# Rescheduling of the side steps in the per-block plan tables for the first and the odd batches

A Trainium2 kernel in raw Bass, reviewed for correctness before it was run.

## The reference

~~~python
import numpy as np
import jax
import jax.numpy as jnp
def _softmax(x, axis=-1):
    return jax.nn.softmax(x, axis=axis)
def _gelu(x):
    return jax.nn.gelu(x, approximate=True)
def _silu(x):
    return jax.nn.silu(x)
def _sigmoid(x):
    return jax.nn.sigmoid(x)
def _layernorm(x, axis=-1, eps=1e-05):
    m = jnp.mean(x, axis=axis, keepdims=True)
    v = jnp.var(x, axis=axis, keepdims=True)
    return (x - m) / jnp.sqrt(v + eps)
def _scatter_add(tgt, idx, src, axis=0):
    return tgt.at[idx].add(src)
def _segment_sum(src, seg, n):
    return jax.ops.segment_sum(src, seg, n)
kernel_name = 'mk_pixart_seq_d1_seqx_r4_8f379d'
def setup_inputs(seed: int=0):
    np.random.seed(seed)
    _w = jnp.asarray
    def _rec_inputs():
        import jax
        import jax.numpy as jnp
        _rk = jax.random.key(seed)
        x = -0.0003929 + 0.9999 * jax.random.normal(jax.random.fold_in(_rk, 1), (8, 512, 256), jnp.float32)
        _lenS = 512 - jax.random.randint(jax.random.fold_in(_rk, 7), (8,), 0, max(1, 512 // 4) + 1, jnp.int32)
        _lenS2 = 64 - jax.random.randint(jax.random.fold_in(_rk, 8), (8,), 0, max(1, 64 // 4) + 1, jnp.int32)
        cond_1024 = 0.00782532 + 1.00527 * jax.random.normal(jax.random.fold_in(_rk, 11), (8, 256), jnp.float32)
        _ctx_1024P = jax.random.normal(jax.random.fold_in(_rk, 12), (8, 16, 256), jnp.float32)
        _ctx_1024c = jax.random.dirichlet(jax.random.fold_in(_rk, 512), 0.3 * jnp.ones((16,), jnp.float32), (8, 64))
        _ctx_1024t = jnp.einsum('bsk,bkd->bsd', _ctx_1024c, _ctx_1024P)
        _ctx_1024t = _ctx_1024t * jax.lax.rsqrt(jnp.mean(jnp.square(_ctx_1024t)) + 1e-12) * 0.953939
        ctx_1024 = -0.000761806 + 0.999296 * (_ctx_1024t + 0.3 * jax.random.normal(jax.random.fold_in(_rk, 612), (8, 64, 256), jnp.float32))
        return (x, cond_1024, ctx_1024)
    x, cond_1024, ctx_1024 = _rec_inputs()
    def _L0_xcond_setup():
        import jax, jax.numpy as jnp
        import numpy as np
        H = 256
        RH = 2 * H
        E = 3
        B, T, P = (8, 512, 64)
        LN_EPS = 1e-05
        def _layer_norm(x, gamma, beta):
            mu = jnp.mean(x, axis=-1, keepdims=True)
            var = jnp.mean(jnp.square(x - mu), axis=-1, keepdims=True)
            return (x - mu) * jax.lax.rsqrt(var + LN_EPS) * gamma + beta
        key = jax.random.key(seed)
        ks = jax.random.split(key, 24)
        s = lambda fan_in: 1.0 / np.sqrt(fan_in)
        inp = {'mix_hidden_states': jax.random.normal(ks[0], (B, T, H), jnp.float32), 'global_anchor': jax.random.normal(ks[1], (B, H), jnp.float32), 'prototype_bank': jax.random.normal(ks[2], (B, P, H), jnp.float32), 'ln_gamma': jnp.ones((H,), jnp.float32), 'ln_beta': jnp.zeros((H,), jnp.float32), 'Wq': jax.random.normal(ks[3], (H, H), jnp.float32) * s(H), 'Wk': jax.random.normal(ks[4], (H, H), jnp.float32) * s(H), 'Wv': jax.random.normal(ks[5], (H, H), jnp.float32) * s(H), 'router_W': jax.random.normal(ks[6], (3 * H, E), jnp.float32) * s(3 * H), 'router_b': jnp.zeros((E,), jnp.float32), 'e_w1': jax.random.normal(ks[7], (E, 3 * H, RH), jnp.float32) * s(3 * H), 'e_b1': jnp.zeros((E, RH), jnp.float32), 'e_w2': jax.random.normal(ks[8], (E, RH, H), jnp.float32) * s(RH), 'e_b2': jnp.zeros((E, H), jnp.float32), 'gate_w1': jax.random.normal(ks[9], (3 * H, H), jnp.float32) * s(3 * H), 'gate_b1': jnp.zeros((H,), jnp.float32), 'gate_w2': jax.random.normal(ks[10], (H, H), jnp.float32) * s(H), 'gate_b2': jnp.zeros((H,), jnp.float32), 'out_w': jax.random.normal(ks[11], (H, H), jnp.float32) * s(H), 'out_b': jnp.zeros((H,), jnp.float32)}
        return inp
    _L0_xcond_all = _L0_xcond_setup()
    _L0_xcond_in = {k: v for k, v in _L0_xcond_all.items() if k in ('ln_gamma', 'ln_beta', 'Wq', 'Wk', 'Wv', 'router_W', 'router_b', 'e_w1', 'e_b1', 'e_w2', 'e_b2', 'gate_w1', 'gate_b1', 'gate_w2', 'gate_b2', 'out_w', 'out_b')}
    del _L0_xcond_all
    return {'x': x, 'cond_1024': cond_1024, 'ctx_1024': ctx_1024, 'L0_xcond_ln_gamma': _L0_xcond_in['ln_gamma'], 'L0_xcond_ln_beta': _L0_xcond_in['ln_beta'], 'L0_xcond_Wq': _L0_xcond_in['Wq'], 'L0_xcond_Wk': _L0_xcond_in['Wk'], 'L0_xcond_Wv': _L0_xcond_in['Wv'], 'L0_xcond_router_W': _L0_xcond_in['router_W'], 'L0_xcond_router_b': _L0_xcond_in['router_b'], 'L0_xcond_e_w1': _L0_xcond_in['e_w1'], 'L0_xcond_e_b1': _L0_xcond_in['e_b1'], 'L0_xcond_e_w2': _L0_xcond_in['e_w2'], 'L0_xcond_e_b2': _L0_xcond_in['e_b2'], 'L0_xcond_gate_w1': _L0_xcond_in['gate_w1'], 'L0_xcond_gate_b1': _L0_xcond_in['gate_b1'], 'L0_xcond_gate_w2': _L0_xcond_in['gate_w2'], 'L0_xcond_gate_b2': _L0_xcond_in['gate_b2'], 'L0_xcond_out_w': _L0_xcond_in['out_w'], 'L0_xcond_out_b': _L0_xcond_in['out_b']}
def reference(x, cond_1024, ctx_1024, L0_xcond_ln_gamma, L0_xcond_ln_beta, L0_xcond_Wq, L0_xcond_Wk, L0_xcond_Wv, L0_xcond_router_W, L0_xcond_router_b, L0_xcond_e_w1, L0_xcond_e_b1, L0_xcond_e_w2, L0_xcond_e_b2, L0_xcond_gate_w1, L0_xcond_gate_b1, L0_xcond_gate_w2, L0_xcond_gate_b2, L0_xcond_out_w, L0_xcond_out_b):
    import jax
    import jax.numpy as jnp
    def _L0_xcond_ref(mix_hidden_states, global_anchor, prototype_bank, ln_gamma, ln_beta, Wq, Wk, Wv, router_W, router_b, e_w1, e_b1, e_w2, e_b2, gate_w1, gate_b1, gate_w2, gate_b2, out_w, out_b):
        import jax, jax.numpy as jnp
        import numpy as np
        H = 256
        RH = 2 * H
        E = 3
        B, T, P = (8, 512, 64)
        LN_EPS = 1e-05
        def _layer_norm(x, gamma, beta):
            mu = jnp.mean(x, axis=-1, keepdims=True)
            var = jnp.mean(jnp.square(x - mu), axis=-1, keepdims=True)
            return (x - mu) * jax.lax.rsqrt(var + LN_EPS) * gamma + beta
        x = mix_hidden_states
        nx = _layer_norm(x, ln_gamma, ln_beta)
        q = nx @ Wq
        k = prototype_bank @ Wk
        v = prototype_bank @ Wv
        scores = jnp.einsum('bth,bph->btp', q, k) * H ** (-0.5)
        weights = jax.nn.softmax(scores, axis=-1)
        evidence = jnp.einsum('btp,bph->bth', weights, v)
        anchor = jnp.broadcast_to(global_anchor[:, None, :], nx.shape)
        combined = jnp.concatenate([nx, evidence, anchor], axis=-1)
        router_logits = combined @ router_W + router_b
        router_probs = jax.nn.softmax(router_logits, axis=-1)
        h = jax.nn.silu(jnp.einsum('btc,ecr->bter', combined, e_w1) + e_b1)
        expert_out = jnp.einsum('bter,erh->bteh', h, e_w2) + e_b2
        routed = jnp.sum(expert_out * router_probs[..., None], axis=-2)
        g = jax.nn.sigmoid(jax.nn.silu(combined @ gate_w1 + gate_b1) @ gate_w2 + gate_b2)
        refined_delta = g * (routed @ out_w + out_b)
        return x + refined_delta
    x = _L0_xcond_ref(x, cond_1024, ctx_1024, L0_xcond_ln_gamma, L0_xcond_ln_beta, L0_xcond_Wq, L0_xcond_Wk, L0_xcond_Wv, L0_xcond_router_W, L0_xcond_router_b, L0_xcond_e_w1, L0_xcond_e_b1, L0_xcond_e_w2, L0_xcond_e_b2, L0_xcond_gate_w1, L0_xcond_gate_b1, L0_xcond_gate_w2, L0_xcond_gate_b2, L0_xcond_out_w, L0_xcond_out_b)
    return x
_drawn_inputs = setup_inputs
def setup_inputs(seed=0):
    import zlib
    import numpy as np
    out = dict(_drawn_inputs(seed))
    spreads = {'L0_xcond_ln_gamma': (1.0, 0.2),
     'L0_xcond_ln_beta': (0.0, 0.622),
     'L0_xcond_router_b': (0.0, 0.8),
     'L0_xcond_e_b1': (0.0, 0.41),
     'L0_xcond_e_b2': (0.0, 0.1),
     'L0_xcond_gate_b1': (0.0, 0.8),
     'L0_xcond_gate_b2': (0.0, 0.8),
     'L0_xcond_out_b': (0.0, 0.1)}
    factors = {}
    for name, (base, spread) in spreads.items():
        noise = np.random.default_rng([zlib.crc32(name.encode()), seed]).standard_normal(out[name].shape)
        drawn = base * np.exp(spread * noise) if base else spread * noise
        out[name] = jnp.asarray(drawn.astype(out[name].dtype))
    for name, factor in factors.items():
        out[name] = (out[name] * factor).astype(out[name].dtype)
    return out
~~~

## The kernel before

This version passed the check below.

Parts that the change does not touch are left out, as marked.

~~~python
from contextlib import ExitStack
import concourse.bass as bass
from concourse import mybir
F32 = mybir.dt.float32
F32R = mybir.dt.float32r
ALU = mybir.AluOpType
ACT = mybir.ActivationFunctionType
AX_X = mybir.AxisListType.X
PART = 128
LN_EPS = 1e-05
SPLIT_PASSES = ((0, 0), (0, 1), (1, 0))
HI, LO = 0, 1
def build(nc, x, cond, ctx, ln_gamma, ln_beta, Wq, Wk, Wv, router_W, router_b,
          e_w1, e_b1, e_w2, e_b2, gate_w1, gate_b1, gate_w2, gate_b2, out_w, out_b, out):
    B, T, H = x.shape
    NP = ctx.shape[1]
    E, _, R = e_w1.shape
    KC = H // PART
    NT = T // PART
    GB = H // PART
    EB = R // PART
    NB = GB + E * EB
    NCOL = NB * PART
    RP = 4
    NPAIR = B // 2
    assert 2 * NP == PART and B * NP == 512 and T == 512 and KC == 2
    FIRST = [0] + [GB + EB * e for e in range(E)]
    COUNT = [GB] + [EB] * E
    COLS = [slice(f * PART, (f + n) * PART) for f, n in zip(FIRST, COUNT)]
    NG = 1 + E
    GROUP_OF = [g for g in range(NG) for _ in range(COUNT[g])]
    STATS_SLOT = 8
    LAG = 2
    SLOTS = B * NB
    EARLY = 2
    es = ExitStack()
    with es:
        def sb(name, shape, dt=F32):
            return es.enter_context(nc.sbuf_tensor(name, shape, dt))
        def sem(name):
            return es.enter_context(nc.semaphore(name))
        XBUFS = 3
        xbuf = sb("xbuf", [PART, XBUFS, NT, H])
        w1n = sb("w1n", [PART, 2, KC, NCOL], F32R)
        VCOL = RP + NCOL
        VCOLS = [slice(RP + c.start if g else 0, RP + c.stop) for g, c in enumerate(COLS)]
        vw_pair = sb("vw_pair", [PART, 2, VCOL], F32R)
        vw = sb("vw", [PART, 2, VCOL], F32R)
        w2 = sb("w2", [PART, 2, E * EB, H], F32R)
        gw2 = sb("gw2", [PART, 2, GB, H], F32R)
        SC = NP + RP
        qkr = sb("qkr", [PART, 2, KC, B, SC], F32R)
        HRING = 3
        h = sb("h", [PART, HRING, 2, T], F32R)
        hf = sb("hf", [PART, 2, T])
        nx = sb("nx", [PART, 2, 2, KC, T], F32R)
        xw = sb("xw", [PART, NT * H])
        xhat = xw[:, :].rearrange("p (t h) -> p t h", t=NT)
        nxf = xw[:, :].rearrange("p (k t) -> p k t", k=KC)
        sm_d = sb("sm_d", [PART, NT, SC])
        sm_e = sb("sm_e", [PART, NT, SC])
        wcat = sb("wcat", [PART, NT, 2, NP], F32R)
        wT = sb("wT", [PART, 2, T], F32R)
        b2o = sb("b2o", [PART, E, H])
        outb_bc = sb("outb_bc", [PART, H])
        gb2_bc = sb("gb2_bc", [PART, H])
        ident = sb("ident", [PART, PART])
        ident_r = sb("ident_r", [PART, PART], F32R)
        ones8 = sb("ones8", [8, PART])
        NROWS = NB + 2 * KC + E * KC + B * KC
        rows = hf[0:NROWS, 0, 0:PART]
        gw2_raw = hf[:, 1, :].rearrange("p (k n) -> p k n", k=GB)
        cols = sb("cols", [PART, NROWS])
        C_B1, C_GAMMA, C_BETA = 0, NB, NB + KC
        C_B2 = C_BETA + KC
        C_COND = C_B2 + E * KC
        zb = sb("zb", [PART, NB, B])
        wr = sb("wr", [PART, 3 * KC, RP])
        rb_bc = sb("rb_bc", [8, E])
        lb = sb("lb", [8, RP])
        lb_diag = sb("lb_diag", [8, B, RP])
        lb_bc = sb("lb_bc", [PART, B, RP])
        stats = sb("stats", [PART, NT, 6])
        mv = sb("mv", [PART, NT, 2])
        ve = sb("ve", [PART, NT])
        rstd = sb("rstd", [PART, NT])
        minus_half = sb("minus_half", [PART, NT])
        red = sb("red", [PART, 3, NT])
        red3 = sb("red3", [PART, 4, NT])
        lgn = sb("lgn", [PART, NT, RP])
        lg = sb("lg", [PART, NT, RP])
        lgd = sb("lgd", [PART, NT, RP])
        lge = sb("lge", [PART, NT, RP])
        ph = sb("ph", [PART, 2, NT, RP])
        raw = ExitStack()
        w1v = raw.enter_context(nc.sbuf_tensor("w1v", [PART, KC, VCOL], F32))
        vT = raw.enter_context(nc.sbuf_tensor("vT", [PART, KC, B * NP], F32))
        STAGES = 3
        stage = raw.enter_context(nc.sbuf_tensor("stage", [PART, STAGES, KC, 512], F32))
        work = raw.enter_context(nc.sbuf_tensor("work", [PART, 5120], F32))
        ctx_raw = work[:, 0:1024].rearrange("p (t h) -> p t h", t=4)
        pT = work[:, 1024:2048].rearrange("p (k n) -> p k n", k=KC)
        wkT = work[:, 2048:2560].rearrange("p (k n) -> p k n", k=KC)
        gT = work[:, 2560:3072].rearrange("p (k n) -> p k n", k=KC)
        wv_raw = work[:, 3072:3584].rearrange("p (k n) -> p k n", k=KC)
        wq_raw = work[:, 3584:4096].rearrange("p (k n) -> p k n", k=KC)
        wk_raw = work[:, 4096:4608].rearrange("p (k n) -> p k n", k=KC)
        wqT = work[:, 4608:5120].rearrange("p (k n) -> p k n", k=KC)
        acc = work[:, 0:1024].rearrange("p (t h) -> p t h", t=NT)
        tg = work[:, 1024:2048].rearrange("p (t h) -> p t h", t=NT)
        bsum = work[:, 2048:3072].rearrange("p (t h) -> p t h", t=NT)
        btmp = work[:, 3072:3584].rearrange("p (i h) -> p i h", i=2)
        ow_raw = work[:, 3584:4096].rearrange("p (k n) -> p k n", k=KC)
        b2_bc = work[:, 4096:4096 + E * KC * PART].rearrange("p (c n) -> p c n", n=PART)
        ewT = work[:, 4096:5120].rearrange("p (k n) -> p k n", k=KC)
        raw.close()
        w1v_lo = sb("w1v_lo", [PART, KC, VCOL], F32R)
        vT_lo = sb("vT_lo", [PART, KC, B * NP], F32R)
        HI_STAGE = (None, 2, 0, 1)
        stage_hi = sb("stage_hi", [PART, STAGES, KC, 512], F32R)
        kept = sb("kept", [PART, 3584])
        work_hi = sb("work_hi", [PART, 5120 - 3584], F32R)
        VGATE = VCOLS[0].stop
        w1v_hi = [work_hi[:, 0:KC * VGATE].rearrange("p (k n) -> p k n", k=KC)] \
            + [stage_hi[:, i, :, :] for i in HI_STAGE[1:]]
        vT_hi = work_hi[:, KC * VGATE:KC * VGATE + KC * (B * NP - PART)] \
            .rearrange("p (k n) -> p k n", k=KC)
        VSPLITS = ("w1v1", "w1v2", "w1v3", "w1v0", "vT")
        VSPLIT = {n: i + 1 for i, n in enumerate(VSPLITS)}
        bank = [es.enter_context(nc.psum_tensor(f"bank{i}", [PART, 512], F32)) for i in range(8)]
        PAIR_BANK = (7, 6, 7, 6)
        FIRST_PAIR_BANK = (3, 4)
        B2_BANK = (6, 5)
        ZBIAS_BANK = (2, 5, 6, 7)
        ZB, AB, MB = (0, 1, 2), (3, 4, 5), (6, 7)
        s_x = [sem(f"s_x{i}") for i in range(XBUFS)]
        s_rows, s_ctx, s_wk, s_wq, s_wv = (sem(n) for n in ("s_rows", "s_ctx", "s_wk", "s_wq", "s_wv"))
        s_wr, s_bc, s_ow, s_gw2 = (sem(n) for n in ("s_wr", "s_bc", "s_ow", "s_gw2"))
        s_w1v = [sem(f"s_w1v{c}") for c in range(NG)]
        s_stage = [sem(f"s_stage{i}") for i in range(STAGES)]
        s_dup = [sem(f"s_dup{c}") for c in range(NG)]
        s_out = sem("s_out")
        s_pool0 = sem("s_pool0")
        s_prep = sem("s_prep")
        s_pv = sem("s_pv")
        s_pa = sem("s_pa")
        s_w1hi, s_w1lo = sem("s_w1hi"), sem("s_w1lo")
        s_gwhi, s_gwlo = sem("s_gwhi"), sem("s_gwlo")
        s_zbc = sem("s_zbc")
        s_zb = sem("s_zb")
        s_b2p, s_b2o = sem("s_b2p"), sem("s_b2o")
        s_vwp, s_phi, s_plo = sem("s_vwp"), sem("s_phi"), sem("s_plo")
        s_vhi, s_vlo = sem("s_vhi"), sem("s_vlo")
        s_ewT, s_ewc = sem("s_ewT"), sem("s_ewc")
        s_fold, s_fhi, s_flo = sem("s_fold"), sem("s_fhi"), sem("s_flo")
        s_ve, s_rstd, s_xhat = sem("s_ve"), sem("s_rstd"), sem("s_xhat")
        s_xT, s_nf, s_nhi, s_nlo = sem("s_xT"), sem("s_nf"), sem("s_nhi"), sem("s_nlo")
        s_sc, s_d, s_e, s_wc, s_wt, s_wT = (sem(n) for n in ("s_sc", "s_d", "s_e", "s_wc", "s_wt", "s_wT"))
        s_lg, s_lgin, s_d3, s_e3, s_ph = (sem(n) for n in ("s_lg", "s_lgin", "s_d3", "s_e3", "s_ph"))
        s_cross, s_s = sem("s_cross"), sem("s_s")
        s_max, s_lgn = sem("s_max"), sem("s_lgn")
        s_z = sem("s_z")
        s_h = sem("s_h")
        s_hlo = sem("s_hlo")
        s_w2 = sem("s_w2")
        s_acc = sem("s_acc")
        s_comb = sem("s_comb")
        s_tg = sem("s_tg")
        s_bs = sem("s_bs")
        s_y = sem("s_y")
        s_o = sem("s_o")
        s_vc, s_gc = sem("s_vc"), sem("s_gc")
        blk = es.enter_context(nc.Block())
        staged = [("n", 0), ("c", 0), ("n", 1), ("c", 1), ("w2", 0), ("n", 2), ("c", 2), ("w2", 1),
                  ("n", 3), ("c", 3), ("w2", 2)]
        assert NG == 4
        def stage_of(kind, g):
            u = staged.index((kind, g))
            return u % STAGES, (s_stage[u % STAGES], 16 * (u // STAGES + 1))
        FIRST_PLAN = {1: ["zb1"], 2: ["ewT0", "split2"], 3: ["fold0"], 4: ["vwp2", "zb2"], 5: ["ewT1"],
                      6: ["xT", "split3"], 7: ["fold1"], 8: ["vwp3", "zb3", "vsplit1"], 9: ["ewT2", "vsplit2"], 10: ["sc"],
                      11: ["fold2"], 12: ["wt", "vsplit3", "vsplit0"], 13: ["lg", "vsplit4"]}
        EVEN_PLAN = {0: ["xT"], 5: ["sc"], 8: ["wt"], 10: ["lg"]}
        ODD_PLAN = {0: ["xT"], 2: ["vwp0"], 3: ["vwp1"], 5: ["sc"], 7: ["vwp2"], 8: ["wt"],  10: ["lg"], 11: ["vwp3"]}
        def plan(engine, b, j, when):
            nxt = b + 1
            at = FIRST_PLAN if b == 0 else ODD_PLAN if b % 2 == 1 else EVEN_PLAN
            steps = []
            for now in at.get(j, ()) if nxt < B else ():
                name = now.rstrip("0123456789")
                n = int(now[len(name):] or 0)
                args, pre, post = {
                    "xT": ((nxt,), {"act": ["nx_hi"], "dve": ["nx_full", "nx_lo"]}, {}),
                    "sc": ((nxt,), {"act": ["exp"], "dve": ["score_max"]}, {"dve": ["weights"]}),
                    "wt": ((nxt,), {"act": ["wT_copy"]}, {}),
                    "lg": ((nxt,), {"act": ["exp_router"], "dve": ["router_max"]}, {"dve": ["router_prob"]}),
                    "vwp": (((b + 1) // 2, n), {"act": ["pair_hi"], "dve": ["pair_lo"]}, {}),
                    "ewT": ((n,), {"act": ["ew_copy"]}, {}),
                    "fold": ((n,), {"act": ["fold_hi"], "dve": ["fold_lo"]}, {}),
                    "zb": ((n,), {"dve": ["z_bias"]}, {}),
                    "split": ((n,), {}, {"act": ["w1_hi"], "dve": ["w1_lo"]}),
                    "vsplit": ((n,), {}, {"act": ["v_hi"], "dve": ["v_lo"]}),
                }[name]
                if engine == "pe":
                    steps += [(name, *args)] if when == "pre" and "split" not in name else []
                else:
                    steps += [(f, *args) for f in (pre if when == "pre" else post).get(engine, [])]
            if when == "post" and engine == "act" and j == GB + LAG:
                steps.append(("gate_tanh", b))
            if when == "post" and engine == "dve":
                if b == 0 and j in (1, 2):
                    steps.append(("stats" if j == 1 else "normalise", 1))
                if b + 2 < B and j in (STATS_SLOT, STATS_SLOT + 2):
                    steps.append(("stats" if j == STATS_SLOT else "normalise", b + 2))
            return steps
        def run_plan(steps, engine, b, j, when):
            for name, *args in plan(engine, b, j, when):
                steps[name](*args)
        PREP = {n: i + 1 for i, n in enumerate(
            ("wkT", "wqT", "pT0", "pT1", "gT", "vT0", "vT1", "cols", "qk0", "qk1", "lb", "lb_bc"))}
        PV = {n: i + 1 for i, n in enumerate(
            ("wkT", "wqT", "pT0", "gT", "cols", "lb", "qk0", "qk1", "lb_bc"))}
        PA = {n: i + 1 for i, n in enumerate(("pT1", "vT0", "vT1", "qk0", "qk1"))}
        def score_parts(half):
            return bank[MB[half]][:, 0:4 * SC].rearrange("p (t a n) -> p t a n", t=2, a=2)
        small = {"gate_b1": (C_B1, gate_b1.rearrange("(r c) -> r c", c=PART)),
                 "e_b1": (C_B1 + GB, e_b1.rearrange("e (i c) -> (e i) c", c=PART)),
                 "gamma": (C_GAMMA, ln_gamma.rearrange("(r c) -> r c", c=PART)),
                 "beta": (C_BETA, ln_beta.rearrange("(r c) -> r c", c=PART)),
                 "e_b2": (C_B2, e_b2.rearrange("e (i c) -> (e i) c", c=PART)),
                 "cond": (C_COND, cond.rearrange("b (i c) -> (b i) c", c=PART))}
        def load_rows(eng, name):
            first, src = small[name]
            eng.dma_start(rows[first:first + src.shape[0], :], src).then_inc(s_rows, 16)
        @blk.sync
        def _(sp):
            def load_x(b):
                sp.dma_start(xbuf[:, b % XBUFS, :, :], x[b].rearrange("(t p) h -> p t h", p=PART))\
                  .then_inc(s_x[b % XBUFS], 16)
            def first_layer(g, part):
                w = gate_w1 if g == 0 else e_w1[g - 1]
                return w[part * H:(part + 1) * H, :].rearrange("(k p) n -> p k n", p=PART)
            def load_w1v(g):
                sp.dma_start(w1v[:, :, RP + COLS[g].start:RP + COLS[g].stop], first_layer(g, 1)).then_inc(s_w1v[g], 16)
            def load_staged(kind, g):
                u = staged.index((kind, g))
                if u >= STAGES:
                    before, bg = staged[u - STAGES]
                    if before == "n":
                        sp.wait_ge(s_w1lo, bg + 1)
                    elif before == "c":
                        sp.wait_ge(s_zbc, bg + 1)
                    else:
                        sp.wait_ge(s_ewT, bg + 1)
                if kind == "w2":
                    dst = stage[:, u % STAGES, :, :].rearrange("p k n -> p (k n)").rearrange(
                        "p (i h) -> p i h", h=H)
                    src = e_w2[g].rearrange("(i p) h -> p i h", p=PART)
                else:
                    dst = stage[:, u % STAGES, :, 0:COUNT[g] * PART]
                    src = first_layer(g, 0 if kind == "n" else 2)
                sp.dma_start(dst, src).then_inc(s_stage[u % STAGES], 16)
            def square(w):
                return w.rearrange("(k p) n -> p k n", p=PART)
            def load_vw(b, g):
                sp.wait_ge(s_plo, NG * (b // 2) + g + 1)
                sp.wait_ge(s_phi, NG * (b // 2) + g + 1)
                if b >= 1:
                    sp.wait_ge(s_z, NB * (b - 1) + FIRST[g] + COUNT[g])
                r = NP * (b % 2)
                for half in range(2):
                    sp.dma_start(vw[NP * half:NP * (half + 1), :, VCOLS[g]].bitcast(F32),
                                 vw_pair[r:r + NP, :, VCOLS[g]].bitcast(F32)).then_inc(s_dup[g], 16)
            sp.dma_start(wk_raw, square(Wk)).then_inc(s_wk, 16)
            sp.dma_start(wq_raw, square(Wq)).then_inc(s_wq, 16)
            sp.dma_start(ctx_raw, ctx.rearrange("b q h -> (b q) h").rearrange("(t p) h -> p t h", p=PART))\
              .then_inc(s_ctx, 16)
            load_x(0)
            sp.dma_start(wv_raw, square(Wv)).then_inc(s_wv, 16)
            load_staged("n", 0)
            load_w1v(0)
            load_staged("c", 0)
            load_w1v(1)
            load_staged("n", 1)
            sp.wait_ge(s_prep, PREP["wqT"])
            sp.dma_start(ow_raw, square(out_w)).then_inc(s_ow, 16)
            load_x(1)
            load_staged("c", 1)
            load_vw(0, 0)
            load_w1v(2)
            load_vw(0, 1)
            load_staged("w2", 0)
            load_staged("n", 2)
            load_w1v(3)
            load_staged("c", 2)
            load_x(2)
            load_staged("w2", 1)
            load_staged("n", 3)
            load_vw(0, 2)
            load_staged("c", 3)
            load_staged("w2", 2)
            load_vw(0, 3)
            def store(b):
                for half in range(2):
                    sp.wait_ge(s_o, 2 * b + half + 1)
                    tiles = slice(2 * half, 2 * half + 2)
                    sp.dma_start(out[b].rearrange("(t p) h -> p t h", p=PART)[:, tiles, :],
                                 xbuf[:, b % XBUFS, tiles, :]).then_inc(s_out, 16)
            for b in range(B):
                for g in range(NG):
                    if b + 1 < B:
                        load_vw(b + 1, g)
                    if g == 0 and b >= 1:
                        store(b - 1)
                        if b + 2 < B:
                            sp.wait_ge(s_out, 32 * b)
                            load_x(b + 2)
            store(B - 1)
            sp.wait_ge(s_out, 32 * B)
        @blk.tensor
        def _(pe):
            readers = {}
            def take(i, last_reader=None):
                if i in readers:
                    pe.wait_ge(*readers[i])
                readers[i] = last_reader
                return bank[i]
            def split_product(dst, pairs, first=True, last=True):
                n = len(pairs) * len(SPLIT_PASSES)
                i = 0
                for lhs, rhs in pairs:
                    for a, c in SPLIT_PASSES:
                        mm = pe.matmul(dst, lhs(a), rhs(c), start=first and i == 0, stop=last and i == n - 1)
                        i += 1
                return mm
            def x_transpose(b):
                pe.wait_ge(s_xhat, b + 1)
                for k in range(KC):
                    dst = take(MB[k], (s_nf, KC * b + k + 1))
                    for t in range(NT):
                        mm = pe.transpose(dst[:, t * PART:(t + 1) * PART], xhat[:, t, k * PART:(k + 1) * PART],
                                          ident[:, :])
                mm.then_inc(s_xT, 1)
            def nx_lhs(b, k, t):
                return lambda part: nx[:, b % 2, part, k, t * PART:(t + 1) * PART]
            def scores(b):
                pe.wait_ge(s_nlo, KC * (b + 1))
                pe.wait_ge(s_nhi, KC * (b + 1))
                for t in range(NT):
                    if t % 2 == 0:
                        dst = take(MB[t // 2], (s_s, 2 * b + t // 2 + 1))
                    o = dst[:, (t % 2) * 2 * SC:(t % 2 + 1) * 2 * SC]
                    for k in range(KC):
                        pe.matmul(o, nx_lhs(b, k, t)(HI), qkr[:, :, k, b, :], start=k == 0, stop=False,
                                  skip_group_check=True)
                        mm = pe.matmul(o[:, 0:SC], nx_lhs(b, k, t)(LO), qkr[:, HI, k, b, :], start=False,
                                       stop=k == KC - 1, skip_group_check=True)
                mm.then_inc(s_sc, 1)
            def w_transpose(b):
                pe.wait_ge(s_wc, b + 1)
                if b == 0:
                    pe.wait_ge(s_pool0, 4)
                dst = take(MB[1], (s_wT, b + 1))
                for t in range(NT):
                    mm = pe.transpose(dst[:, t * PART:(t + 1) * PART].bitcast(F32R),
                                      wcat[:, t, :, :].rearrange("p a n -> p (a n)"), ident_r[:, :])
                mm.then_inc(s_wt, 1)
            def logits(b):
                pe.wait_ge(s_wT, b + 1)
                pe.wait_ge(s_dup[0], 32 * (b + 1))
                dst = take(MB[1], (s_lgin, b + 1))
                for t in range(NT):
                    mm = pe.matmul(dst[:, 2 * t * RP:2 * (t + 1) * RP], wT[:, b % 2, t * PART:(t + 1) * PART],
                                   vw[:, :, 0:RP], start=True, stop=True)
                mm.then_inc(s_lg, 1)
            def pair_product(pair, g, dst=None):
                pe.wait_ge(s_w1v[g], 16)
                done = (s_plo, NG * pair + g + 1)
                dst = take(dst if dst is not None else PAIR_BANK[g], done)
                if g == 0 and pair == 0:
                    pe.wait_ge(s_pool0, 5)
                n = VCOLS[g].stop - VCOLS[g].start
                if pair == 0:
                    for k in range(KC):
# ... lines 385 to 427 left out
            def b2_product():
# ... lines 429 to 436 left out
                mm.then_inc(s_b2p, 1)
            steps = {"xT": x_transpose, "sc": scores, "wt": w_transpose, "lg": logits, "vwp": pair_product,
                     "ewT": w2_transpose, "fold": w2_fold, "zb": anchor_product}
            done = 0
# ... lines 441 to 684 left out
        def _(dve):
# ... lines 686 to 753 left out
            def router_max(b):
# ... lines 755 to 757 left out
                link(dve.tensor_tensor(lgn[:, :, :], src[:, :, LO, :], lgn[:, :, :], ALU.add))
                dve.tensor_tensor(lg[:, :, :], src[:, :, HI, :], lgn[:, :, :], ALU.add).then_inc(s_lgin, 1)
                dve.wait_ge(s_lgin, b + 1)
                link(dve.tensor_reduce(red3[:, 0, :], lg[:, :, 0:E], AX_X, ALU.max))
                if b >= 1:
                    dve.wait_ge(s_e3, b)
                dve.tensor_tensor(lgd[:, :, 0:E], lg[:, :, 0:E], over_last(red3[:, 0, :], E),
                                  ALU.subtract).then_inc(s_d3, 1)
            def router_prob(b):
# ... lines 767 to 1004 left out
_INS = ["x", "cond_1024", "ctx_1024", "L0_xcond_ln_gamma", "L0_xcond_ln_beta", "L0_xcond_Wq", "L0_xcond_Wk",
# ... lines 1006 to 1008 left out
def kernel(**inputs):
# ... lines 1010 to 1015 left out
    for name in _INS:
        a = _np.ascontiguousarray(inputs[name])
        arrays[f"in_{name}_dram"] = a
        args.append(nc.dram_tensor(f"in_{name}_dram", a.shape, _mybir.dt.from_np(a.dtype), kind="ExternalInput").ap())
    shape = tuple(inputs["x"].shape)
    args.append(nc.dram_tensor("out_0_dram", shape, _mybir.dt.float32, kind="ExternalOutput").ap())
# ... lines 1022 to 1025 left out
~~~

## The change

The kernel hides each next batch's preparation (transposes, attention scores, softmax transpose, router logits, pair products) and the one-time weight splits between the first-layer blocks of the current batch. The plan tables say which step goes before or after which block j, and PE, ACT and DVE read the same tables. The edit packs `vsplit3` and `vsplit4`, two of the last weight splits of the first batch, one block earlier and moves the softmax transpose to the last block. In odd batches the first pair product comes ahead of the x transpose and the remaining steps move back by one block, to spread the load on the shared PSUM banks and on the vector and scalar engines.

~~~diff
--- before.py
+++ after.py
@@ -178,11 +178,11 @@
             u = staged.index((kind, g))
             return u % STAGES, (s_stage[u % STAGES], 16 * (u // STAGES + 1))
         FIRST_PLAN = {1: ["zb1"], 2: ["ewT0", "split2"], 3: ["fold0"], 4: ["vwp2", "zb2"], 5: ["ewT1"],
                       6: ["xT", "split3"], 7: ["fold1"], 8: ["vwp3", "zb3", "vsplit1"], 9: ["ewT2", "vsplit2"], 10: ["sc"],
-                      11: ["fold2"], 12: ["wt", "vsplit3", "vsplit0"], 13: ["lg", "vsplit4"]}
+                      11: ["fold2", "vsplit3"], 12: ["vsplit0", "vsplit4"], 13: ["wt"]}
         EVEN_PLAN = {0: ["xT"], 5: ["sc"], 8: ["wt"], 10: ["lg"]}
-        ODD_PLAN = {0: ["xT"], 2: ["vwp0"], 3: ["vwp1"], 5: ["sc"], 7: ["vwp2"], 8: ["wt"],  10: ["lg"], 11: ["vwp3"]}
+        ODD_PLAN = {1: ["vwp0"], 2: ["xT"], 4: ["vwp1"], 6: ["sc"], 8: ["vwp2"], 9: ["wt"],  11: ["lg"], 12: ["vwp3"]}
         def plan(engine, b, j, when):
             nxt = b + 1
             at = FIRST_PLAN if b == 0 else ODD_PLAN if b % 2 == 1 else EVEN_PLAN
             steps = []
~~~

## The check

The check is the build for the chip, then a run in the instruction-level simulator with its race detector on. The run must end, and the outputs must be finite and agree with the reference within bounds. The ways it can end:

A. it passes
B. a data race: two accesses to the same memory (SBUF, PSUM or DRAM) that nothing orders, a PSUM bank conflict among them
C. a semaphore race: a wait that different increments can meet, or an increment or clear that is not ordered with a wait and can change what the wait sees
D. deadlock or hang: instructions wait on each other for ever, whether the build finds the cycle, the simulator stops, or the run times out
E. NaN or inf turns up in an output or on the way
F. wrong values: finite, but they differ from the reference by more than the check allows
G. a read of memory that was never written or still holds another tile's data, or an access out of bounds
H. the build refuses the kernel: no space, an operand or instruction that the hardware rules do not allow, or a check of the builder such as low-precision accumulation
I. the chip stops the program with an error

## The review, before the run

**Step inventory, the riskiest part.** `plan` emits the transposes, scores and router logits for `nxt = b + 1` only from the table entries, so each table used with `nxt < B` must hold `xT`, `sc`, `wt` and `lg` once.
- `EVEN_PLAN` holds all four, and so does the new `ODD_PLAN` (2, 6, 9, 11).
- The new `FIRST_PLAN` has `6: ["xT", ...]`, `10: ["sc"]` and `13: ["wt"]`. The old `13: ["lg", "vsplit4"]` became `12: ["vsplit0", "vsplit4"]`, and no `lg` remains.
- NB = 2 + 3·4 = 14, so j = 13 is the last block. No other line changed, so nothing else supplies the step.

For batch 1, therefore, PE never runs `logits(1)`, ACT never runs `exp_router(1)`, and DVE never runs `router_max(1)` or `router_prob(1)`. All four drop out together, so PE, ACT and DVE do not stall in trip 0 itself.

**Semaphore counts.** The waits are absolute.
- `logits(b)` ends with `mm.then_inc(s_lg, 1)`. `router_max(b)` increments `s_lgin` once and then does `dve.wait_ge(s_lgin, b + 1)`.
- With batch 0 prepared before the loop and batch 1 skipped, the next call is `router_max(2)`, from `ODD_PLAN` slot 11 in trip 1.
- By then `s_lgin` has one increment from batch 0 and one from this call, 2 in all, but the wait asks for 3. DVE is the only incrementer and is stopped in that wait. The hidden wait on `s_lg` should also ask for 3 where PE has given 2.
- DVE may stop sooner. Combining batch 1 needs `ph` slot 1, which `router_prob(1)` should fill. A wait of the form `s_ph >= 2` sees only 1 and blocks.
- Once DVE stops, the banks it drains are not released, PE stops in `take`, and SP stops in `store` on `s_o`. This is a circular wait in trip 1.

**Could it fail otherwise first?** If the combine had no `s_ph` wait, it would read the unwritten half of `ph`, which the simulator fills with NaN. A dedicated `s_ph`, and the same-engine waits seen elsewhere in DVE code, make that unlikely. No assertion in the visible code counts the plan's steps, so a build refusal has no support.

**Moved splits: safe.** The order 1, 2, 3, 0, 4 still matches `VSPLITS`.
- `vsplit3` moves to after block 11 and writes `stage_hi` slot 1. That slot last held `("w2", 2)` (index 10, 10 % 3 = 1), which `ewT2` reads at block 9.
- `vsplit0` and `vsplit4` write `work_hi`, which aliases `ow_raw` and `ewT`. Their last listed reader is `fold2` at block 11, still earlier.
- Apart from the splits themselves, raw `w1v` and `vT` are last used by pair 0 at `vwp3`, block 8.

**PSUM banks: safe.** Bank 7 is shared by `xT`, `sc`, `wt`, `lg` and pair groups 0 and 2, and in trip 0 also by `ewT`, `fold` and `zb3`. `take` recomputes the previous reader in program order, so placing `vwp0` before `xT` only changes which wait is emitted. `wt` at block 13 leaves `(s_wT, 2)`, which `vwp0` of trip 1 waits on, and `wT_copy` still runs.

**Odd-plan shifts: safe.** `sc` at 6 follows `xT` at 2, `wt` at 9 follows `sc`, and `lg` at 11 follows `vwp0` at 1, whose reload `logits` awaits through `s_dup[0]`. `xhat` is rewritten by `normalise` after block 10, well after `xT` at 2. Trip 7 is empty because `nxt < B` fails.

**Shapes, dtypes, numerics:** no operand changes.

**Least trusted:** `FIRST_PLAN` entries 11 to 13, where a required step has no place.

A 2%, B 1%, C 1%, D 90%, E 1%, F 1%, G 3%, H 1%, I 0%.

Forecast: D.

## The result

The version deadlocked.

~~~text
DeadlockException: Deadlock detected!
simulate(): machine quiescent with 8 timeline(s) still parked — deadlock:
  core 0 I-1107: parked on SemWait { wait: SyncWait { sync_type: semaphore, id: 170, ant_name: Some("s_hlo"), wait_mode: sem_ge_imm, wait_value: Some(21), wait_reg: None }, receive_overhead_ns: 12 }
  core 0 I-126: parked on SemWait { wait: SyncWait { sync_type: semaphore, id: 177, ant_name: Some("s_o"), wait_mode: sem_ge_imm, wait_value: Some(1), wait_reg: None }, receive_overhead_ns: 0 }
  core 0 I-3630: parked on SemWait { wait: SyncWait { sync_type: semaphore, id: 154, ant_name: Some("s_d"), wait_mode: sem_ge_imm, wait_value: Some(3), wait_reg: None }, receive_overhead_ns: 8 }
  core 0 I-3632: parked on DeviceAcquire { device: Engine { engine: Activation, component: WAIT_STAGE }, role: OTHER, parts: DeviceParts { mask: 65535, mode: 0 } }
  core 0 I-4551: parked on SemWait { wait: SyncWait { sync_type: semaphore, id: 160, ant_name: Some("s_lgin"), wait_mode: sem_ge_imm, wait_value: Some(2), wait_reg: None }, receive_overhead_ns: 7 }
  core 0 I-4553: parked on DeviceAcquire { device: Engine { engine: DVE, component: WAIT_STAGE }, role: OTHER, parts: DeviceParts { mask: 65535, mode: 0 } }
  core 0 I-4555: parked on DeviceAcquire { device: Engine { engine: DVE, component: WAIT_STAGE }, role: OTHER, parts: DeviceParts { mask: 65535, mode: 0 } }
  core 0 I-5551: parked on SemWait { wait: SyncWait { sync_type: semaphore, id: 163, ant_name: Some("s_ph"), wait_mode: sem_ge_imm, wait_value: Some(2), wait_reg: None }, receive_overhead_ns: 8 }
  Core 0: DVE waits for an instruction of its own.
  Core 0: DVE is stuck at I-4551 (TensorTensor, kernel.py:741): s_lgin (Sem160) is 1 and must be >= 2. DVE I-4614 (TensorTensor, kernel.py:759) would add 1, but comes 41 instructions after this wait, on the same engine; 5 more instructions would add to it.
  Core 0: ACT is stuck at I-3630 (Activation, kernel.py:601): s_d (Sem154) is 2 and must be >= 3. DVE I-4553 (TensorTensor, kernel.py:743) would add 1, but comes 1 instruction after I-4551, where DVE is stuck; 5 more instructions would add to it.
  Core 0: PL is stuck at I-5551 (EventSemaphore, just before kernel.py:958): s_ph (Sem163) is 1 and must be >= 2. DVE I-4639 (TensorTensor, kernel.py:773) would add 1, but comes 57 instructions after I-4551, where DVE is stuck; 5 more instructions would add to it.
[cut]
~~~

## The repair

A later version passed the same check. Against the failing version:

~~~diff
--- before.py
+++ after.py
@@ -173,21 +173,21 @@
         blk = es.enter_context(nc.Block())
         staged = [("n", 0), ("c", 0), ("n", 1), ("c", 1), ("w2", 0), ("n", 2), ("c", 2), ("w2", 1),
                   ("n", 3), ("c", 3), ("w2", 2)]
         assert NG == 4
         def stage_of(kind, g):
             u = staged.index((kind, g))
             return u % STAGES, (s_stage[u % STAGES], 16 * (u // STAGES + 1))
         FIRST_PLAN = {1: ["zb1"], 2: ["ewT0", "split2"], 3: ["fold0"], 4: ["vwp2", "zb2"], 5: ["ewT1"],
                       6: ["xT", "split3"], 7: ["fold1"], 8: ["vwp3", "zb3", "vsplit1"], 9: ["ewT2", "vsplit2"], 10: ["sc"],
-                      11: ["fold2", "vsplit3"], 12: ["vsplit0", "vsplit4"], 13: ["wt"]}
+                      11: ["fold2"], 12: ["wt", "vsplit3", "vsplit0"], 13: ["lg", "vsplit4"]}
         EVEN_PLAN = {0: ["xT"], 5: ["sc"], 8: ["wt"], 10: ["lg"]}
-        ODD_PLAN = {1: ["vwp0"], 2: ["xT"], 4: ["vwp1"], 6: ["sc"], 8: ["vwp2"], 9: ["wt"],  11: ["lg"], 12: ["vwp3"]}
+        ODD_PLAN = {0: ["xT"], 3: ["vwp0"], 4: ["vwp1"], 5: ["sc"], 7: ["vwp2"], 8: ["wt"],  10: ["lg"], 11: ["vwp3"]}
         def plan(engine, b, j, when):
             nxt = b + 1
             at = FIRST_PLAN if b == 0 else ODD_PLAN if b % 2 == 1 else EVEN_PLAN
             steps = []
             for now in at.get(j, ()) if nxt < B else ():
                 name = now.rstrip("0123456789")
                 n = int(now[len(name):] or 0)
                 args, pre, post = {
                     "xT": ((nxt,), {"act": ["nx_hi"], "dve": ["nx_full", "nx_lo"]}, {}),
~~~

## Why

**The fault.** `plan` builds the `xT`, `sc`, `wt` and `lg` steps for batch `b + 1` on PE, ACT and DVE from one table. In the failing version the end of `FIRST_PLAN` reads `11: ["fold2", "vsplit3"], 12: ["vsplit0", "vsplit4"], 13: ["wt"]`. The entry `"lg"`, which stood at 13 before, is gone. In trip b = 0, `logits(1)`, `exp_router(1)`, `router_max(1)` and `router_prob(1)` are therefore emitted on no engine.

**The arithmetic.** The totals in the message show the gap. A complete kernel would run `router_max` B = 8 times, and each run adds 1 to `s_lgin`.
- `s_lgin` stands at 1, I-4614 would add 1, and "5 more instructions would add to it". That makes 7.
- `s_ph` stands at 1, with 1 and 5 to come. That also makes 7.
- `s_d` stands at 2, with 1 and 5 to come. That makes 8, so the score step is complete and only the router step is short by one.

**The order of events.**
1. The pending `s_d` increment, I-4553, is the third of eight. By `plan`'s pairing of `score_max` with `exp`, it belongs to batch 2, which `ODD_PLAN` prepares in trip b = 1 at `6: ["sc"]`.
2. In DVE order, I-4551 (kernel.py:741) comes first. It waits for `s_lgin >= 2`, where the value is 1.
3. The next DVE instruction that adds to `s_lgin` is I-4614, 41 instructions later. Its line, kernel.py:759, is the printed `dve.tensor_tensor(lg[:, :, :], src[:, :, HI, :], lgn[:, :, :], ALU.add).then_inc(s_lgin, 1)` in `router_max`. In `ODD_PLAN`, `lg` (11) follows `sc` (6), so this is `router_max(2)`.
4. The waiter stands ahead of its next supplier, which is on the same engine. The tool says "DVE waits for an instruction of its own."

The tool traces the stops on ACT and PL to this one. ACT's I-3630 needs `s_d >= 3` from I-4553, which is behind I-4551. PL's I-5551 needs `s_ph >= 2` from I-4639, 57 instructions behind I-4551. The parked wait for `s_o >= 1` matches `sp.wait_ge(s_o, 2 * b + half + 1)` in `store(0)`.

**The repair.** The cure is `13: ["lg", "vsplit4"]`. It restores batch 1's router step on PE, ACT and DVE, so `s_lgin` reaches 2 before the batch 2 score step asks for it. This supplies the missing work and does not merely quiet the check.

With `wt` back at 12, `lg` again follows it by one block. Putting `vsplit3` and `vsplit4` back returns the table to its earlier passing form, and nothing in the message calls for those moves. The new `ODD_PLAN` has nothing to do with the missing increment: the failing one already held `xT`, `sc`, `wt` and `lg` once each.

**Not settled.** The repair changed both tables together. Keeping the failing tables and writing `13: ["wt", "lg"]` would be the smallest edit that supplies the step, but it is not run. Whether the failing `ODD_PLAN` or the moved splits are sound by themselves is also not run. The lines around 741 are left out. That the wait guards `lgn` against being overwritten is likely but not shown. The chain from I-4551 to the wait on `s_hlo >= 21` is cut from the tool text.

## On a chip

Yes, a chip would hang as well: the wait is for a count that only a later instruction of the same engine can supply, and VectorE's queue is strictly in order. This rests on the code, on the tool message and on two pages of the Trainium skill: "TensorE: Matmul & The Clock Gate", which gives VectorE a strict first-in, first-out queue, and "Debugging Trainium Hangs", which lists unsatisfiable semaphore waits as a cause of kernel hangs. No run on a chip is shown.

## The review in hindsight

The forecast was right, and the deciding step was the inventory: each table must hold `xT`, `sc`, `wt` and `lg` once, "and no `lg` remains". Counting `s_lgin` from that gave a DVE wait that only DVE could satisfy.

The exact stopping point differed. The review put the main stop in `router_max(2)`, at a count of 2 against 3. DVE stopped earlier in trip 1, in the batch 2 score step, at 1 against 2. That wait lies in left-out lines, so the visible code could not show it.

The review allowed that "DVE may stop sooner" through a wait for `s_ph >= 2`. Such a wait exists and is stuck, but on PL. Calling the result "a circular wait" through PE and SP was loose: DVE blocks itself, and the stop the tool explains on ACT only follows.

## What to carry to other kernels

When a schedule table is edited, list the steps each table must contain and tick them off one by one; a step dropped from a shared table vanishes from all engines at once, so the loss may only show a trip later. With waits on absolute counts, compare the number of increments over the whole kernel with the number of batches. In a deadlock report, adding the current value to the pending increments gives that total, and a semaphore that falls one short points to a missing step or a missing increment.
